# A change to a kernel

A Trainium2 kernel in Tile. Each change is traced through the code before it is run; then its result is given, and at the end why.

## The inputs

From the reference program:

~~~python
kernel_name = 'mk_seq_preln_d2_jaxref_r4_9938b0'
~~~

The reference program's inputs, by name, type and shape:

~~~text
L0_attn_x: float32 [4, 1024, 256]
L0_attn_W_qkv: float32 [256, 768]
L0_attn_W_out: float32 [256, 256]
L0_ffn_gate_w: float32 [256, 8]
L0_ffn_gate_b: float32 [8]
L0_ffn_rw1: float32 [8, 256, 512]
L0_ffn_rb1: float32 [8, 512]
L0_ffn_rw2: float32 [8, 256, 512]
L0_ffn_rb2: float32 [8, 512]
L0_ffn_rw3: float32 [8, 512, 256]
L0_ffn_rb3: float32 [8, 256]
L0_ffn_sw1: float32 [2, 256, 512]
L0_ffn_sb1: float32 [2, 512]
L0_ffn_sw2: float32 [2, 256, 512]
L0_ffn_sb2: float32 [2, 512]
L0_ffn_sw3: float32 [2, 512, 256]
L0_ffn_sb3: float32 [2, 256]
L1_attn_wq: float32 [256, 256]
L1_attn_bq: float32 [256]
L1_attn_wk: float32 [256, 256]
L1_attn_bk: float32 [256]
L1_attn_wv: float32 [256, 256]
L1_attn_bv: float32 [256]
L1_attn_wo: float32 [256, 256]
L1_attn_bo: float32 [256]
L1_attn_gamma: float32 [256]
L1_attn_beta: float32 [256]
L1_ffn_gate_w: float32 [256, 8]
L1_ffn_experts: float32 [8, 256, 256]
~~~

## The kernel

This version passes the check below. Parts that the changes do not touch are left out, as marked.

~~~python
from contextlib import ExitStack
import concourse.bass as bass
import concourse.tile as tile
from concourse import mybir
from concourse._compat import with_exitstack
from concourse.masks import make_identity
F32 = mybir.dt.float32
F32R = mybir.dt.float32r
BF16 = mybir.dt.bfloat16
I32 = mybir.dt.int32
U32 = mybir.dt.uint32
AF = mybir.ActivationFunctionType
ALU = mybir.AluOpType
AX = mybir.AxisListType
PSUM = bass.MemoryType.PSUM
P = 128
D = 256
NB = 4
S = 1024
NT = NB * S // P
UT = 4
UN = UT * P
NU = NT // UT
H = 16
DH = 16
WIN = 64
# ... lines 27 to 29 left out
CAP = S // E
EPS = 1e-5
CLIP = 1e-6
NEG = -1e30
@with_exitstack
def two_layers(
    ctx: ExitStack,
    tc: tile.TileContext,
    x_in: bass.AP,
    w_qkv: bass.AP,
    w_out: bass.AP,
    gate0_w: bass.AP,
    gate0_b: bass.AP,
    rw1: bass.AP,
    rb1: bass.AP,
    rw2: bass.AP,
    rb2: bass.AP,
    rw3: bass.AP,
    rb3: bass.AP,
    sw1: bass.AP,
    sb1: bass.AP,
    sw2: bass.AP,
    sb2: bass.AP,
    sw3: bass.AP,
    sb3: bass.AP,
    wq: bass.AP,
    bq: bass.AP,
    wk: bass.AP,
    bk: bass.AP,
    wv: bass.AP,
    bv: bass.AP,
    wo: bass.AP,
    bo: bass.AP,
    gamma: bass.AP,
    beta: bass.AP,
    gate1_w: bass.AP,
    experts: bass.AP,
    out: bass.AP,
):
    nc = tc.nc
    mm = nc.tensor.matmul
    in_turn = []
    def on_tensor(do, *args, **kw):
        if not in_turn:
            return do(*args, **kw)
        with ExitStack() as behind:
            for ins in in_turn[1:]:
                behind.enter_context(tc.issue_after(ins))
            done = do(*args, **kw)
        in_turn[1:] = [done.ins]
        return done
    def mm_on(*args, **kw):
        return on_tensor(nc.tensor.matmul, *args, **kw)
    def turn_on(*args, **kw):
        return on_tensor(nc.tensor.transpose, *args, **kw)
    const = ctx.enter_context(tc.tile_pool(name="const", bufs=1))
    small = ctx.enter_context(tc.tile_pool(name="small", bufs=3))
    work = ctx.enter_context(tc.tile_pool(name="work", bufs=3))
    banks = ctx.enter_context(ExitStack())
    sets = {}
    def open_banks(**sizes):
        banks.close()
        sets.clear()
        for name, n in sizes.items():
            sets[name] = banks.enter_context(
                tc.tile_pool(name=f"ps_{name}", bufs=n, space=PSUM)
            )
    def open_pairs():
        open_banks(two=3, acc=1, misc=1)
    def two_banks():
        return sets["two"].tile([P, 1024], F32, tag="two", name="two")
    def lone_bank(name: str):
        name = name if name in sets else "one"
        return sets[name].tile([P, 512], F32, tag=name, name=name)
    def bank_pair():
        if "one" in sets:
            return [lone_bank("one") for _ in range(2)]
        two = two_banks()
        return [two[:, :512], two[:, 512:]]
    def acc_bank():
        return lone_bank("acc")
    def misc_bank():
        return lone_bank("misc")
    open_banks(one=8)
    def one_bank():
        turns.append(0)
        return acc_bank() if len(turns) % 2 else misc_bank()
    turns = []
    x_rows = x_in.rearrange("b s d -> (b s) d")
    out_rows = out.rearrange("b s d -> (b s) d")
    x_t = []
    for i in range(NT):
        xt = const.tile([P, D], F32, tag=f"x{i}", name=f"x{i}")
        nc.sync.dma_start(out=xt, in_=x_rows[i * P : (i + 1) * P, :])
        x_t.append(xt)
    ident = const.tile([P, P], F32, tag="ident", name="ident")
    make_identity(nc, ident)
    eps_t = const.tile([P, 1], F32, tag="eps", name="eps_t")
    nc.vector.memset(eps_t, EPS)
    dsel = const.tile([P, P], F32, tag="dsel", name="dsel")
    nc.gpsimd.memset(dsel, 0.0)
    nc.gpsimd.affine_select(
        out=dsel,
        in_=dsel,
        compare_op=ALU.not_equal,
        fill=1.0,
        base=-DH,
        pattern=[[-32, 4], [0, 32]],
        channel_multiplier=1,
    )
    minus_row = const.tile([P, 1], F32, tag="minus_row", name="minus_row")
    nc.vector.tensor_reduce(minus_row, dsel, AX.X, ALU.max, negate=True)
    mv_all = const.tile([P, NT, 2], F32, tag="mv_all", name="mv_all")
    rstd_all = const.tile([P, NT], F32, tag="rstd_all", name="rstd_all")
    def note(i: int):
        st = small.tile([P, 6], F32, tag="st", name="st")
        nc.vector.bn_stats(st, x_t[i])
        nc.vector.bn_aggr(mv_all[:, i, :], st)
    def roots(i0: int, i1: int):
        std = small.tile([P, NT], F32, tag="std", name="std")
        nc.scalar.activation(std[:, i0:i1], mv_all[:, i0:i1, 1], AF.Sqrt, bias=eps_t)
        nc.vector.reciprocal(rstd_all[:, i0:i1], std[:, i0:i1])
    def normalise(*args, **kw):
        for _ in normalise_steps(*args, **kw):
            pass
    def normalise_steps(
        u: int, xnT, base: int, each=None, into=None, bank=one_bank
    ):
        for j in range(UT):
            i = u * UT + j
            xn = into(i) if into else work.tile([P, D], F32, tag="xn", name="xn")
            nc.vector.tensor_scalar(
                xn, x_t[i], mv_all[:, i, 0:1], rstd_all[:, i : i + 1], ALU.subtract, ALU.mult
            )
            if each is not None:
                each(i, xn)
            tp = bank()
            for kc in range(2):
                nc.tensor.transpose(tp[:, kc * P : (kc + 1) * P], xn[:, kc * P : (kc + 1) * P], ident)
            nc.scalar.copy(
                xnT[:, :, (i - base) * P : (i - base + 1) * P],
                tp[:, : 2 * P].rearrange("p (k t) -> p k t", k=2),
            )
            yield
    with ExitStack() as lc:
# ... lines 175 to 181 stand in the diff
        )
        wqk_t = []
        with tc.tile_pool(name="a0_raw", bufs=1) as rpool:
            for n in range(2):
                w_raw = rpool.tile([P, 2, D], F32, name=f"w_raw{n}")
                nc.scalar.dma_start(
                    out=w_raw,
                    in_=w_qkv[:, n * D : (n + 1) * D].rearrange("(k p) e -> p k e", p=P),
                )
                w_t = wpool.tile([P, 2, D], F32, name=f"wqk_t{n}")
                for kc in range(2):
                    for j in range(2):
                        half = slice(j * P, (j + 1) * P)
                        (nc.vector if j else nc.gpsimd).tensor_copy(
                            w_t[:, kc, half].rearrange("p (r g d) -> p g r d", r=4, d=DH),
                            w_raw[:, kc, half].rearrange("p (g r d) -> p g r d", r=4, d=DH),
                        )
                wqk_t.append(w_t)
        wo_t = wpool.tile([P, 2, D], F32, name="wo0_t")
        nc.scalar.dma_start(out=wo_t, in_=w_out.rearrange("(k p) e -> p k e", p=P))
        behind_f = wpool.tile([P, WIN], F32, name="behind_f")
        nc.gpsimd.memset(behind_f, 0.0)
        for h in range(2):
            rows = slice(WIN * h, WIN * h + WIN)
            nc.gpsimd.affine_select(
                out=behind_f[rows], in_=behind_f[rows], compare_op=ALU.is_ge, fill=1.0,
                base=0, pattern=[[-1, WIN]], channel_multiplier=1,
            )
        behind = wpool.tile([P, 1, WIN], I32, name="behind")
        nc.vector.tensor_copy(behind[:, 0, :], behind_f)
        low_rows = wpool.tile([P, 1], F32, name="low_rows")
        spread = wpool.tile([P, P], F32, name="spread")
        nc.gpsimd.memset(spread, 0.0)
        nc.gpsimd.affine_select(
            out=spread.rearrange("p (r c) -> p r c", r=4)[:, :, :DH],
            in_=spread.rearrange("p (r c) -> p r c", r=4)[:, :, :DH],
            compare_op=ALU.not_equal, fill=1.0,
            base=0, pattern=[[-32, 4], [-1, DH]], channel_multiplier=1,
        )
        nc.vector.tensor_reduce(low_rows, spread, AX.X, ALU.max)
        zeros = spread[:DH]
        nc.vector.memset(zeros, 0.0)
        q_buf, k_buf = [], []
        for n in range(2):
            q = wpool.tile([P, 4, S], F32, name=f"qT{n}")
            nc.vector.memset(q[:, 1::2], 0.0)
            q_buf.append(q)
            k = wpool.tile([P, 4, S], F32, name=f"kT{n}")
            k_buf.append(k)
        vals, mixed, xns = {}, {}, {}
        def centre(u: int):
            for i in range(u * UT, u * UT + UT):
                xns[i] = pool.tile([P, D], F32, tag="xn0", name="xn0", bufs=UT)
                nc.vector.tensor_scalar(
                    xns[i], x_t[i], mv_all[:, i, 0:1], rstd_all[:, i : i + 1],
                    ALU.subtract, ALU.mult,
# ... lines 238 to 244 stand in the diff
        def project(u: int):
            b, uu = divmod(u, S // UN)
            ahead = list(range((u + 1) * UT, (u + 4) * UT)) if u in (1, 4) else []
            def more():
                if ahead:
                    for t in ahead[:2]:
                        note(t)
# ... lines 252 to 259 stand in the diff
                    turn_on(tp[:, kc * P : (kc + 1) * P], xn[:, kc * P : (kc + 1) * P], ident)
                nc.scalar.copy(
# ... lines 262 to 267 stand in the diff
            q, k = q_buf[b % 2], k_buf[b % 2]
            if b < 2 and uu == 0:
                nc.vector.tensor_copy(
                    k[:, 1::2].rearrange("p (g o) s -> p g o s", o=1),
                    minus_row.unsqueeze(1).unsqueeze(1).to_broadcast([P, 2, 1, S]),
                )
            for n in range(2):
                for j in range(2):
                    ps = misc_bank()
                    for kc in range(2):
                        mm_on(
                            ps,
                            lhsT=wqk_t[n][:, kc, j * P : (j + 1) * P],
                            rhs=xnT[:, kc, :],
                            start=(kc == 0),
                            stop=(kc == 1),
                        )
                    if n:
                        nc.vector.tensor_scalar(
                            k[:, 2 * j, cols], ps, low_rows, minus_row, ALU.mult, ALU.add
                        )
                        high = pool.tile([P, UN], F32, tag="high", name="high")
                        nc.scalar.copy(high, ps)
                    else:
                        high = q[:, 2 * j, cols]
                        nc.scalar.activation(high, ps, AF.Copy, scale=DH**-0.5)
                    for r in range(4):
                        nc.sync.dma_start(
                            out=(k if n else q)[32 * r : 32 * r + DH, 2 * j + 1, cols],
                            in_=high[32 * r + DH : 32 * r + 32],
                        )
                        for g in range(2 * j, 2 * j + (1 if b < 2 else 2)) if n == 0 else ():
                            nc.sync.dma_start(
                                out=q[32 * r + DH : 32 * r + DH + 1, g, cols].rearrange(
                                    "o (a c) -> o a c", c=P
                                ),
                                in_=zeros[4 * r : 4 * r + 4],
# ... lines 305 to 336 stand in the diff
            q, k = q_buf[b % 2], k_buf[b % 2]
            scs = [misc_bank() for _ in range(4)]
            for g in range(4):
                for h in range(2):
                    own = t * P + WIN * h
                    for r in range(4):
                        rows = slice(32 * r, 32 * r + 32)
                        out = scs[r][WIN * h : WIN * h + WIN]
                        parts = (
                            [(0, k[rows, g, own - WIN : own + WIN])]
                            if own
                            else [
                                (0, k[rows, g, 0:1].to_broadcast([32, WIN])),
                                (WIN, k[rows, g, :WIN]),
                            ]
                        )
                        for n, (c, keys) in enumerate(parts):
                            mm_on(
                                out[:, g * P + c : g * P + c + keys.shape[-1]],
                                lhsT=q[rows, g, own : own + WIN],
                                rhs=keys,
                                start=(g == 0 and n == 0),
                                stop=(g == 3 and n == len(parts) - 1),
                                skip_group_check=True,
                            )
            tops[i] = small.tile([P, 4, 4], F32, tag="top0", name="top0")
            for r, sc in enumerate(scs):
                by_group = sc.rearrange("p (g o c) -> p g o c", g=4, o=2)
                nc.vector.copy_predicated(
                    by_group[:, :, 1], behind.to_broadcast([P, 4, WIN]), by_group[:, :, 0]
                )
                nc.vector.tensor_reduce(tops[i][:, r, :], by_group[:, :, 1], AX.X, ALU.max)
        def put_maxima(i: int):
            b, t = divmod(i, ST)
            ps = misc_bank()
            turn_on(ps[:H, :P], tops.pop(i).rearrange("p r g -> p (r g)"), ident)
            topT = small.tile([H, P], F32, tag="topT", name="topT")
            nc.vector.tensor_copy(topT, ps[:H, :P])
            for r in range(4):
                nc.sync.dma_start(
                    out=q_buf[b % 2][32 * r + DH : 32 * r + DH + 1, :, t * P : (t + 1) * P],
                    in_=topT[4 * r : 4 * r + 4, :],
                )
        def weigh(i: int):
            b, t = divmod(i, ST)
            q, k = q_buf[b % 2], k_buf[b % 2]
            scs = [misc_bank() for _ in range(4)]
            c = t * P
            for g in range(4):
                for h in range(2):
                    pieces = (
                        [(0, P, c + WIN * h)]
                        if h == 0 or t == 0
                        else [(0, WIN, c - WIN), (WIN, P, c + WIN)]
                    )
                    for n, (c0, c1, key) in enumerate(pieces):
                        for r in range(4):
                            rows = slice(32 * r, 32 * r + 32)
                            mm_on(
                                scs[r][WIN * h : WIN * h + WIN, g * P + c0 : g * P + c1],
                                lhsT=k[rows, g, key : key + WIN],
                                rhs=q[rows, g, c + c0 : c + c1],
                                start=(g == 0 and n == 0),
                                stop=(g == 3 and n == len(pieces) - 1),
                                skip_group_check=True,
                            )
            pt = pool.tile([P, 4, 4, 2, WIN], F32, tag="pT0", name="pT0", bufs=LAG + 2)
            for r, sc in enumerate(scs):
                nc.scalar.activation(
                    pt[:, r], sc.rearrange("p (g o c) -> p g o c", g=4, o=2), AF.Exp
                )
            for ab in range(2):
                heads = pt[:, 2 * ab : 2 * ab + 2].rearrange("p r g o c -> p (r g) o c")
                for h in range(2):
                    rows = slice(WIN * h, WIN * h + WIN)
                    for o in range(2):
                        part = heads[rows, :, o]
                        if o == h:
                            nc.gpsimd.affine_select(
                                out=part, in_=part, compare_op=ALU.is_ge, fill=0.0,
                                base=0, pattern=[[0, 8], [1, WIN]], channel_multiplier=-1,
                            )
                        elif h == 1 and t == 0:
                            nc.gpsimd.memset(part, 0.0)
                        else:
                            nc.gpsimd.affine_select(
                                out=part, in_=part, compare_op=ALU.is_ge, fill=0.0,
                                base=-1, pattern=[[0, 8], [-1, WIN]], channel_multiplier=1,
                            )
            return pt
        def sums(i: int, pt, oT_ps):
            v, w = vals.pop(i), mixed.pop(i)
            for g in range(4):
                for o in range(2):
# ... lines 431 to 437 stand in the diff
                            stop=True,
                            skip_group_check=True,
                        )
        def put_out(i: int, oT):
            ps = misc_bank()
            for g in range(4):
                turn_on(ps[:, g * P : (g + 1) * P], oT[:, g * P : (g + 1) * P], ident)
            by_head = ps.rearrange("p (h c) -> p h c", h=H)
            rec = small.tile([P, H, 1], F32, tag="rec0", name="rec0")
            nc.vector.reciprocal(rec[:, :, 0], by_head[:, :, DH])
            c = pool.tile([P, D], F32, tag="ctx", name="ctx0")
            nc.vector.tensor_tensor(
                c.rearrange("p (h d) -> p h d", h=H),
                by_head[:, :, :DH],
                rec.to_broadcast([P, H, DH]),
                ALU.mult,
            )
            yield
            ps = misc_bank()
            for kc in range(2):
                turn_on(ps[:, kc * P : (kc + 1) * P], c[:, kc * P : (kc + 1) * P], ident)
            cT = pool.tile([P, 2, P], F32, tag="cT", name="cT0")
            nc.scalar.copy(cT.rearrange("p k t -> p (k t)"), ps[:, :D])
            yield
            y_ps = misc_bank()
            for kc in range(2):
                mm_on(y_ps[:, :D], lhsT=cT[:, kc, :], rhs=wo_t[:, kc, :], start=(kc == 0), stop=(kc == 1))
            nc.vector.tensor_tensor(x_t[i], x_t[i], y_ps[:, :D], ALU.add)
            note(i)
        AHEAD = 3
        job, done, middle, late = [], [], [], []
        def more_of(steps: int):
            for _ in range(steps):
                if job and next(job[0], job) is job:
                    job.pop()
        in_turn.append("all")
        for i in range(UT):
            note(i)
        roots(0, UT)
        centre(0)
        for _ in project(0):
            pass
        for i in range(UT, 2 * UT):
            note(i)
        roots(UT, 2 * UT)
        centre(1)
        job.append(project(1))
        for i in range(AHEAD):
            maxima(i)
            more_of(3)
            put_maxima(i)
        more_of(99)
        centre(2)
        pts, oTs = {}, {}
        for i in range(NT + LAG + 3):
            last, m = i - LAG, i + AHEAD
# ... lines 494 to 523 stand in the diff
        tc.add_manual_dep(
            ins,
            other.name,
            mybir.DependencyInfo(mybir.DependencyClass.Sync, mybir.DependencyReason.DATA),
            reason="pace",
        )
    fc = ctx.enter_context(ExitStack())
    fpool = fc.enter_context(tc.tile_pool(name="f1_w", bufs=1))
    fdram = fc.enter_context(tc.tile_pool(name="f1_d", bufs=1, space=bass.MemoryType.DRAM))
    GB = 2
    GE = GB * E
    TB = S // P
    GT = GB * TB
    gw1 = fpool.tile([P, 2, E], F32, name="gw1")
    nc.sync.dma_start(out=gw1, in_=gate1_w.rearrange("(k p) e -> p k e", p=P))
    expert_no_i = fpool.tile([P, E], I32, name="expert_no_i")
    nc.gpsimd.iota(expert_no_i, pattern=[[1, E]], base=0, channel_multiplier=0)
    expert_no = fpool.tile([P, 1, E], F32, name="expert_no")
    nc.vector.tensor_copy(expert_no[:, 0, :], expert_no_i)
    first_slot = fpool.tile([P, 1, E], F32, name="first_slot")
    nc.vector.tensor_scalar(first_slot, expert_no, float(CAP), -1.0, ALU.mult, ALU.add)
    place1_i = fpool.tile([P, 1], I32, name="place1_i")
    nc.gpsimd.iota(place1_i, pattern=[[0, 1]], base=1, channel_multiplier=1)
    place1 = fpool.tile([P, 1], F32, name="place1")
    nc.vector.tensor_copy(place1, place1_i)
    gates = fpool.tile([P, NT, E], F32, name="gates")
    xn_d = [fdram.tile([S, D], F32, name=f"xn_d{b}") for b in range(NB)]
    y_d = [fdram.tile([E * CAP + 1, D], F32, name=f"y_d{b}") for b in range(NB)]
    rank_d = [fdram.tile([S * E, 1], F32, name=f"rank_d{b}") for b in range(GB)]
    none = fpool.tile([P, S * E // P], F32, name="none")
    nc.gpsimd.memset(none, 0.0)
    for b in range(GB):
        nc.gpsimd.dma_start(out=rank_d[b].rearrange("(p n) o -> p (n o)", p=P), in_=none)
    for b in range(NB):
        nc.gpsimd.dma_start(
            out=y_d[b][E * CAP :, :].rearrange("o (p n) -> (o p) n", p=4), in_=none[:4, :]
        )
    ones1 = fpool.tile([P, P], F32, name="ones1")
    nc.gpsimd.memset(ones1, 1.0)
    ffn0 = ExitStack()
    with ExitStack() as lc:
        wpool = ffn0.enter_context(tc.tile_pool(name="f0_w", bufs=1))
        spool = ffn0.enter_context(tc.tile_pool(name="f0_s", bufs=2))
        pool = ffn0.enter_context(tc.tile_pool(name="f0", bufs=2))
        f0pool = pool
        SPARE = 4
        kept = ExitStack()
        kpool = kept.enter_context(tc.tile_pool(name="f0_k", bufs=1))
        xnT = wpool.tile([P, 2, NT * P], F32, name="xnT_f0")
        dram = fc.enter_context(tc.tile_pool(name="f0_d", bufs=1, space=bass.MemoryType.DRAM))
        NE = E + 2
        BT = 2 * P
        NTILE = 2 * NT + E - 1
        PAIRS = (NTILE - E - 1) // 2
        NBLK = NTILE - PAIRS
        order = []
        for n in range(PAIRS):
            order.append((2 * n, 2, n))
            if (n + 1) * (NBLK - PAIRS) // PAIRS > n * (NBLK - PAIRS) // PAIRS:
                n = PAIRS + n * (NBLK - PAIRS) // PAIRS
                order.append((PAIRS + n, 1, n))
        xs_d = dram.tile([NTILE * P, D], F32, name="xs_d")
        ys_d = dram.tile([NTILE * P, D], F32, name="ys_d")
        gw = wpool.tile([P, 2, E], F32, name="gw")
        nc.sync.dma_start(out=gw, in_=gate0_w.rearrange("(k p) e -> p k e", p=P))
        gb = wpool.tile([P, E], F32, name="gb")
        nc.gpsimd.dma_start(out=gb, in_=gate0_b.partition_broadcast(P))
        sb3_b = wpool.tile([P, D], F32, name="sb3_b")
        for k in range(2):
            t = pool.tile([P, D], F32, tag="yr0", name="sb3_k", bufs=7)
            nc.gpsimd.dma_start(out=t, in_=sb3[k].partition_broadcast(P))
            if k == 0:
                nc.gpsimd.tensor_scalar(sb3_b, t, 0.5, None, ALU.mult)
            else:
                nc.gpsimd.tensor_scalar(t, t, 0.5, None, ALU.mult)
                nc.gpsimd.tensor_tensor(sb3_b, sb3_b, t, ALU.add)
        down_i = wpool.tile([P, E], I32, name="down_i")
        nc.gpsimd.iota(down_i, pattern=[[-1, E]], base=E, channel_multiplier=0)
        down = wpool.tile([P, 1, E], F32, name="down")
        nc.vector.tensor_copy(down[:, 0, :], down_i)
# ... lines 604 to 629 left out
        def gate(u: int):
            ps = one_bank()
            for j in range(UT):
                i = u * UT + j
                for kc in range(2):
                    mm(
                        ps[:, j * E : (j + 1) * E],
                        lhsT=xnT[:, kc, i * P : (i + 1) * P],
# ... lines 638 to 690 left out
        def shared_steps(e: int, weights, u: int):
            w1_t, w2_t, w3_t = weights
            cols = slice(u * UN, (u + 1) * UN)
            glu = f0pool.tile([P, NF, UN], F32, tag="glu", name="glu")
            for f in range(NF):
                ps = two_banks()
                for n, w_t in enumerate((w1_t, w2_t)):
                    for kc in range(2):
                        mm(
                            ps[:, n * 512 : (n + 1) * 512],
                            lhsT=w_t[:, kc, f * P : (f + 1) * P],
                            rhs=xnT[:, kc, cols],
# ... lines 703 to 705 left out
                act = f0pool.tile([P, UN], F32, tag="act", name="act", bufs=3)
                nc.scalar.activation(act, ps[:, :512], AF.Silu, bias=bT[0][:, f, e : e + 1])
                done = nc.vector.scalar_tensor_tensor(
# ... lines 709 to 711 left out
            for jp in range(UT // 2):
                ps = one_bank()
                for jj in range(2):
                    j = 2 * jp + jj
                    for f in range(NF):
                        mm(
                            ps[:, jj * D : (jj + 1) * D],
# ... lines 719 to 723 left out
                for jj in range(2):
                    i = u * UT + 2 * jp + jj
                    done = nc.vector.scalar_tensor_tensor(
                        x_t[i],
                        ps[:, jj * D : (jj + 1) * D],
# ... lines 729 to 749 left out
        for u in range(NU):
            normalise(u, xnT, 0, into=kept_rows)
# ... lines 752 to 767 left out
            if u % 2 == 0:
                shared(E, first, next(due))
# ... lines 770 to 774 left out
        ps = one_bank()
# ... lines 776 to 928 left out
        def up(xbT, ws, nt: int, n: int):
# ... lines 930 to 932 left out
            for f0 in range(0, NF, fs):
                ps = two_banks()
                for m, w_t in enumerate(ws[:2]):
                    for ff in range(fs):
                        f = f0 + ff
                        for kc in range(2):
                            mm_on(
# ... lines 940 to 963 left out
        def down(glu, w3_t, b3_t, t0: int, nt: int):
            ps = one_bank()
            for a in range(nt):
                for f in range(NF):
                    mm_on(
# ... lines 969 to 987 left out
        last = None
        for m, (t0, nt, n) in enumerate(order):
# ... lines 990 to 995 left out
            if last:
                down(*last)
            last = glu, ws[2], b3_t, t0, nt
        down(*last)
# ... lines 1000 to 1003 left out
    def gate_steps(i0: int, i1: int, bank, lag: int):
# ... lines 1005 to 1037 left out
        ps = bank()
        for j, xT in enumerate(xTs):
            for kc in range(2):
                mm_on(
# ... lines 1042 to 1055 left out
    def share_steps(g: int, bank, lag: int):
        mine = gates[:, g * GT : (g + 1) * GT, :]
        by_seq = mine.rearrange("p (b t) e -> p b t e", b=GB)
        for _ in range(8):
# ... lines 1060 to 1064 left out
            mm_on(
# ... lines 1066 to 1109 left out
        ps = bank()
# ... lines 1111 to 1122 left out
    def choose_halves(g: int, bank, chosen, after, pool, parts: int = 2):
# ... lines 1124 to 1147 left out
        last = []
        def behind(do, *args, **kw):
            with ExitStack() as order:
                for ins in last:
                    order.enter_context(tc.issue_after(ins))
                last[:] = [do(*args, **kw).ins]
# ... lines 1154 to 1215 left out
    def turned(xgs, pool):
        ps = one_bank()
        for h, xg in enumerate(xgs):
            for kc in range(2):
                c = (2 * h + kc) * P
                nc.tensor.transpose(ps[:, c : c + P], xg[:, kc * P : (kc + 1) * P], ident)
        xgT = pool.tile([P, 4, P], F32, tag="xgT", name="xgT", bufs=3)
        nc.scalar.copy(xgT.rearrange("p k t -> p (k t)"), ps)
        return xgT
    def experts_on(g: int, xgs, pool, w_all):
# ... lines 1226 to 1245 left out
        last = None
        for m in range(GE // 2 + 1):
            if m < GE // 2:
                xgT = turned(xgs[2 * m : 2 * m + 2], pool)
            if m:
                product(m - 1, last)
            last = xgT
    def half_experts(g: int, part: int, m: int, xgs, pool, w_all):
        slot_gate = chosen[g, part][0]
        with ExitStack() as order:
            if part:
                order.enter_context(tc.issue_after(newest["ranks"]))
            xgT = turned(xgs, pool)
        ps = two_banks()
# ... lines 1260 to 1329 left out
    with ExitStack() as lc:
        wpool = lc.enter_context(tc.tile_pool(name="a1_w", bufs=1, side="right"))
        apool = lc.enter_context(tc.tile_pool(name="a1_e", bufs=2, side="right"))
        dram = lc.enter_context(tc.tile_pool(name="a1_d", bufs=2, space=bass.MemoryType.DRAM))
        HN = S // H
        HU = UN // HN
# ... lines 1336 to 1338 left out
        wv_t = wpool.tile([P, 2, D], F32, name="wv_t")
        nc.sync.dma_start(out=wv_t, in_=wv.rearrange("(k p) e -> p k e", p=P))
        wqk_t = []
        for n, w in enumerate((wq, wk)):
# ... lines 1343 to 1345 left out
            nc.vector.tensor_scalar(
                w_t.rearrange("p k (d c) -> p k d c", c=H),
                w_raw.rearrange("p k (c d) -> p k d c", d=DH),
                1.0 if n else DH**-0.5, None, ALU.mult,
# ... lines 1350 to 1352 left out
        for n, b in enumerate((bq, bk)):
            nc.sync.dma_start(
                out=b_raw[2 * n : 2 * n + 2].rearrange("g (d c) -> g d c", c=H),
                in_=b.rearrange("(c g d) -> g d c", g=2, c=H),
            )
        ps = one_bank()
# ... lines 1359 to 1361 left out
        nc.vector.tensor_scalar(b_col[:, :2], b_col[:, :2], DH**-0.5, None, ALU.mult)
        bv_b = wpool.tile([P, 1, 8, DH], F32, name="bv_b")
        for c2 in range(2):
            nc.sync.dma_start(
                out=bv_b[64 * c2 : 64 * c2 + 64, 0],
                in_=bv.rearrange("(k c d) -> c k d", c=2, d=DH)[c2].partition_broadcast(64),
            )
        HR = 4 * DH
# ... lines 1370 to 1384 left out
        halves, vals, normed = {}, {}, {}
        newest = {}
        def project(u: int):
            xnT = normed[u] = apool.tile([P, 2, UN], F32, tag="xnT", name="xnT_a1", bufs=1)
            for jp in range(UT // 2):
                xns = []
                for i in (u * UT + 2 * jp, u * UT + 2 * jp + 1):
# ... lines 1392 to 1398 left out
                ps = misc_bank()
# ... lines 1400 to 1403 left out
                nc.scalar.copy(
                    xnT[:, :, 2 * jp * P : 2 * (jp + 1) * P],
# ... lines 1406 to 1409 left out
            for n, w_t in enumerate(wqk_t):
                ps = bank_pair()
                for g in range(2):
                    for kc in range(2):
                        mm_on(
                            ps[g],
                            lhsT=w_t[:, kc, g * P : (g + 1) * P],
                            rhs=xnT[:, kc, :],
# ... lines 1418 to 1420 left out
                split = apool.tile([P, 2, 2, UN], F32R, tag="split", name="split")
# ... lines 1422 to 1429 left out
                d = dram.tile([HU, 2, DH, H, HN], F32, tag=f"halves{n}", name=f"halves{n}")
# ... lines 1431 to 1438 left out
        def values(u: int):
            xnT = normed.pop(u)
            v_t = pool.tile([P, HU, 8, 32], F32, tag="v_t", name="v_t")
            nc.gpsimd.memset(v_t.rearrange("p h k c -> p (h k) c")[:, :, DH:], 1.0)
            for hq in range(HU // 4):
                ps = misc_bank()
                for hh in range(4):
                    t0 = (4 * hq + hh) * HN
                    for kc in range(2):
                        for c2 in range(2):
                            mm_on(
                                ps[64 * c2 : 64 * c2 + 64, hh * P : (hh + 1) * P],
                                lhsT=xnT[:, kc, t0 : t0 + HN],
                                rhs=wv_t[:, kc].rearrange("p (k c d) -> p c k d", c=2, d=DH)[:, c2],
# ... lines 1453 to 1455 left out
                nc.vector.tensor_tensor(
                    v_t[:, 4 * hq : 4 * hq + 4, :, :DH],
                    ps.rearrange("p (h k d) -> p h k d", k=8, d=DH),
                    bv_b.to_broadcast([P, 4, 8, DH]),
# ... lines 1460 to 1462 left out
            vals[u] = v_t
        def load(p: int):
            u, i = divmod(p, UT)
            q_st, k_st = q_ring[p % RING].bitcast(F32), k_ring[p % RING].bitcast(F32)
            for hh in range(2):
# ... lines 1468 to 1470 left out
                for m in range(2):
                    row = HR * hh + 2 * DH * m
                    nc.sync.dma_start(out=q_st[row : row + 2 * DH], in_=q_d)
                    for row in (row, row + DH):
                        nc.sync.dma_start(
                            out=k_st[row : row + DH], in_=k_d[DH * m : DH * m + DH]
                        )
        def maxima(p: int, j: int, kk: int, tops):
            q_st, k_st = q_ring[p % RING], k_ring[p % RING]
            if "one" in sets and kk:
# ... lines 1481 to 1484 left out
            for hh in range(2):
                rows = slice(HR * hh, HR * hh + HR)
                mm_on(
# ... lines 1488 to 1493 left out
            if whole:
                last = nc.vector.tensor_reduce(tops[:, :, j, kk], whole[0], AX.X, ALU.max)
            else:
                for hh in range(2):
                    last = nc.vector.tensor_reduce(
                        tops[:, hh, j, kk : kk + 1], sc[hh], AX.X, ALU.max
                    )
            newest["vector"] = last.ins
        def max_rows(p: int, tops):
# ... lines 1503 to 1506 left out
            ps = misc_bank()
# ... lines 1508 to 1523 left out
        def scores(p: int, k: int, rp: int):
# ... lines 1525 to 1527 left out
            for top in range(2):
                for hh in range(2):
                    rows = slice(HR * hh, HR * hh + HR)
                    mm_on(
# ... lines 1532 to 1543 left out
        def sums(p: int, k: int, hh: int, pts, oT_ps):
            n = 2 * p + hh
            for r in range(4):
                newest["tensor"] = mm_on(
                    oT_ps[32 * r : 32 * r + 32, hh * D : (hh + 1) * D],
                    lhsT=vals[n // HU][:, n % HU, k, :],
# ... lines 1550 to 1555 left out
        def put_out(i: int, oT):
            ps = misc_bank()
            for g in range(4):
                turn_on(
                    ps[:, g * P : (g + 1) * P], oT[:, g].rearrange("p h n -> p (h n)"), ident
                )
            by_chunk = ps.rearrange("p (g r c) -> p r g c", g=4, r=4)
            rec = small.tile([P, 4, 4, 1], F32, tag="rec1", name="rec1")
            nc.vector.reciprocal(rec[:, :, :, 0], by_chunk[:, :, :, DH])
            c = pool.tile([P, D], F32, tag="ctx", name="ctx")
            nc.vector.tensor_tensor(
                c.rearrange("p (r g d) -> p r g d", r=4, g=4),
                by_chunk[:, :, :, :DH],
                rec.to_broadcast([P, 4, 4, DH]),
                ALU.mult,
            )
            yield 1
            yield 0
            ps = misc_bank()
            for kc in range(2):
                turn_on(ps[:, kc * P : (kc + 1) * P], c[:, kc * P : (kc + 1) * P], ident)
            cT = pool.tile([P, 2, P], F32, tag="cT", name="cT")
            nc.scalar.copy(cT.rearrange("p k t -> p (k t)"), ps[:, :D])
            yield 1
            yield 0
            y_ps = misc_bank()
            for kc in range(2):
                mm_on(y_ps[:, :D], lhsT=cT[:, kc, :], rhs=wo_t[:, kc, :], start=(kc == 0), stop=(kc == 1))
            y = pool.tile([P, D], F32, tag="y", name="y", bufs=5)
            nc.vector.tensor_scalar(
                y, x_t[i], mv_all[:, i, 0:1], rstd_all[:, i : i + 1], ALU.subtract, ALU.mult
            )
            nc.gpsimd.tensor_tensor(y, y, bo_b, ALU.add)
            nc.vector.tensor_tensor(y, y, y_ps[:, :D], ALU.add)
            ys.append(y)
            yield 1
            if i in TOGETHER:
                tail = finish(i + 1 - len(ys), list(ys))
                ys.clear()
                between.append(tail)
        def finish(i0: int, ys):
# ... lines 1597 to 1626 left out
            gating.append(gate_steps(i0, i0 + n, misc_bank, 2 if lag else 0))
            if i0 + n == GT:
                gating.append(share_steps(0, misc_bank, 2))
                gating.append(then(lambda: sort.append(
                    choose_steps(0, misc_bank, chosen, chose)
# ... lines 1632 to 1658 left out
        AHEAD = 12
        KT = 8
        outs, projects, between, gating, sort, aside = [], [], [], [], [], []
        def step(jobs) -> int:
            while jobs:
                did = next(jobs[0], None)
                if did is not None:
                    return did
                jobs.pop(0)
# ... lines 1668 to 1680 left out
        def maxima_step(m: int, kk: int):
# ... lines 1682 to 1687 left out
            if j == KT - 1 and kk == 1:
                if "one" in sets:
                    noted.append(p)
                else:
                    max_rows(p, top_parts.pop(p))
# ... lines 1693 to 1705 left out
        def take(lag: int):
            while len(landing) > lag:
                i, k, yr = landing.pop(0)
# ... lines 1709 to 1729 left out
        def stacks():
# ... lines 1731 to 1739 left out
            for m in range(AHEAD):
# ... lines 1741 to 1749 left out
        for u in range(NU - SPARE, NU):
            for done in shared_steps(E + 1, second, u):
# ... lines 1752 to 1754 left out
                for _ in range(0 if n <= 3 else 2 if n % 3 else 1):
                    fetch(*next(to_fetch), done)
                if n > 1:
                    next(beside, None)
                if n > 12:
                    next(beside, None)
# ... lines 1761 to 1784 left out
        before, oT_ps = None, None
        open_banks(one=5, two=1, acc=1)
        in_turn.append("all")
        for s in range(NP * KT + 1):
# ... lines 1789 to 1799 left out
            if k == 1:
                oT_ps = acc_bank()
# ... lines 1802 to 1804 left out
            for half in range(2 if p < NP else 0):
                pts.append(scores(p, k, half))
                maxima_step(s + AHEAD, half)
            for half in range(2 if s else 0):
                sums(*divmod(s - 1, KT), half, before, oT_ps)
            for n in due:
                max_rows(n, top_parts.pop(n))
# ... lines 1812 to 1814 left out
            if k == 0 and s:
                oT = work.tile([P, 4, 2, HN], F32, tag="oT", name="oT1", bufs=2)
                nc.scalar.copy(
                    oT.rearrange("p g h n -> p h g n"),
                    oT_ps.rearrange("p (h g n) -> p h g n", h=2, g=4),
                )
                outs.append(put_out(p - 1, oT))
# ... lines 1822 to 1827 left out
    with ExitStack() as lc:
# ... lines 1829 to 1863 left out
        for _ in range(4):
            next(choose)
        experts_on(0, xgs0, pool, w_all)
        for _ in range(8):
            next(choose)
        src_row = sources(read_ranks(), GT)
        rest = iter([(b, t) for b in range(GB) for t in range(TB)])
        def some_back(n: int):
            with tc.issue_after(newest["rows"]):
                for _ in range(n):
                    b, t = next(rest)
# ... lines 1875 to 1894 left out
        while not ready:
            next(choose)
# ... lines 1897 to 1899 left out
        for m in range(0, E, 2):
# ... lines 1901 to 1903 left out
            next(choose)
# ... lines 1905 to 1950 left out
def kernel(**inputs):
# ... lines 1952 to 1958 left out
    for name in _INS:
        a = _np.ascontiguousarray(inputs[name])
        arrays[f"in_{name}_dram"] = a
        args.append(nc.dram_tensor(f"in_{name}_dram", a.shape, _mybir.dt.from_np(a.dtype), kind="ExternalInput").ap())
    for i, (shape, dtype) in enumerate(_OUTS):
        dt = _mybir.dt.from_np(_np.dtype(dtype))
        args.append(nc.dram_tensor(f"out_{i}_dram", shape, dt, kind="ExternalOutput").ap())
# ... lines 1966 to 1970 left out
~~~

## The check

Each version is built for the chip and then run in the instruction-level simulator with its race detector on. The run must end, and the outputs must be finite and agree with the reference within bounds. A version can fail by a data race, a semaphore race, a deadlock, NaN or inf, wrong values, a read of memory that it has not written, or a refusal by the build. The simulator fills memory that was never written with NaN and refuses most reads of bytes that still belong to an earlier tile. Tile gives a tile its slot at its first write; tiles of one tag take their slots in the order in which the code first writes them, while other ready work may be reordered; a deadlock over slots is found when the kernel is built. The race detector takes semaphore waits and drains, with what follows from them, as order. Queue order serves between TensorE's matmuls and transposes, except in the row-tile case below; on another engine it does not order a compute instruction's write after an earlier compute instruction's read, whatever the distance. It also counts as data races, when nothing orders them, two engines on one PSUM bank and 32-partition quadrant, reads included; two matmuls from different row tiles of one tiling mode into one bank and quadrant; and two Pool instructions in which different Q7 cores both read or both write the same 16 partitions, the cores being counted from each operand's start partition. A wait on an engine's compute instruction covers its earlier compute instructions. Most reads of SBUF or PSUM bytes last written under another tensor's name are refused, padding included.

## Change 1, to the kernel above

~~~diff
--- before.py
+++ after.py
@@ -175,7 +175,7 @@
         wpool = lc.enter_context(tc.tile_pool(name="a0_w", bufs=1))
         pool = lc.enter_context(tc.tile_pool(name="a0", bufs=2))
         ST = S // P
-        LAG = 1
+        LAG = 2
         wv_t = wpool.tile([P, 2, D], F32, name="wv0_t")
         nc.scalar.dma_start(
             out=wv_t, in_=w_qkv[:, 2 * D :].rearrange("(k p) e -> p k e", p=P)
@@ -238,7 +238,7 @@
                 )
         def mixed_of(i: int):
             if i not in mixed:
-                mixed[i] = pool.tile([P, H, 32], F32, tag="w0", name="w0", bufs=11)
+                mixed[i] = pool.tile([P, H, DH + 1], F32, tag="w0", name="w0", bufs=13)
                 if i % ST == 0:
                     nc.gpsimd.memset(mixed[i][WIN:], 0.0)
             return mixed[i]
@@ -252,8 +252,8 @@
                     del ahead[:2]
                     if not ahead:
                         roots((u + 1) * UT, (u + 4) * UT)
-            xnT = pool.tile([P, 2, UN], F32, tag="xnT", name="xnT_a0", bufs=1)
-            for j in range(UT):
+            xnT = pool.tile([P, 2, UN], F32, tag="xnT", name="xnT_a0")
+            def turned(j: int):
                 xn = xns.pop(u * UT + j)
                 tp = misc_bank()
                 for kc in range(2):
@@ -262,6 +262,31 @@
                     xnT[:, :, j * P : (j + 1) * P],
                     tp[:, : 2 * P].rearrange("p (k t) -> p k t", k=2),
                 )
+            def valued(j: int):
+                i = u * UT + j
+                ps = misc_bank()
+                for kc in range(2):
+                    mm_on(
+                        ps[:, :D],
+                        lhsT=xnT[:, kc, j * P : (j + 1) * P],
+                        rhs=wv_t[:, kc, :],
+                        start=(kc == 0),
+                        stop=(kc == 1),
+                    )
+                v = pool.tile([P, H, DH + 1], F32, tag="v0", name="v0", bufs=12)
+                nc.gpsimd.memset(v[:, :, DH:], 1.0)
+                nc.vector.tensor_copy(
+                    v[:, :, :DH], ps[:, :D].rearrange("p (h d) -> p h d", d=DH)
+                )
+                vals[i] = v
+                nc.sync.dma_start(out=mixed_of(i)[:WIN], in_=v[:WIN])
+                if (i + 1) % ST:
+                    nc.sync.dma_start(out=mixed_of(i + 1)[WIN:], in_=v[WIN:])
+            for j in range(UT + 1):
+                if j < UT:
+                    turned(j)
+                if j:
+                    valued(j - 1)
                 more()
                 yield
             cols = slice(uu * UN, (uu + 1) * UN)
@@ -305,32 +330,6 @@
                             )
                     more()
                     yield
-            for jp in range(UT // 2):
-                ps = misc_bank()
-                for jj in range(2):
-                    j = 2 * jp + jj
-                    for kc in range(2):
-                        mm_on(
-                            ps[:, jj * D : (jj + 1) * D],
-                            lhsT=xnT[:, kc, j * P : (j + 1) * P],
-                            rhs=wv_t[:, kc, :],
-                            start=(kc == 0),
-                            stop=(kc == 1),
-                        )
-                for jj in range(2):
-                    i = u * UT + 2 * jp + jj
-                    v = pool.tile([P, H, 32], F32, tag="v0", name="v0", bufs=10)
-                    nc.gpsimd.memset(v[:, :, DH:], 1.0)
-                    nc.vector.tensor_copy(
-                        v[:, :, :DH],
-                        ps[:, jj * D : (jj + 1) * D].rearrange("p (h d) -> p h d", d=DH),
-                    )
-                    vals[i] = v
-                    nc.sync.dma_start(out=mixed_of(i)[:WIN], in_=v[:WIN])
-                    if (i + 1) % ST:
-                        nc.sync.dma_start(out=mixed_of(i + 1)[WIN:], in_=v[WIN:])
-                more()
-                yield
         tops = {}
         def maxima(i: int):
             b, t = divmod(i, ST)
@@ -431,7 +430,7 @@
                     for r in range(4):
                         c = g * P + o * WIN
                         mm_on(
-                            oT_ps[32 * r : 32 * r + 32, c : c + WIN],
+                            oT_ps[32 * r : 32 * r + DH + 1, c : c + WIN],
                             lhsT=(v if o else w)[:, 4 * g + r, :],
                             rhs=pt[:, r, g, o, :],
                             start=True,
@@ -494,30 +493,31 @@
             if i % UT == 0 and i // UT + 2 < NU:
                 more_of(99)
                 job.append(project(i // UT + 2))
+            steps = ((1, 1, 1), (1, 1, 1), (1, 1, 0), (1, 0, 0))[i % UT]
             if i < NT:
                 pts[i] = weigh(i)
+            if late:
+                next(late.pop(), None)
+            more_of(steps[0])
             if m < NT:
                 maxima(m)
+            if AHEAD <= m - 1 < NT:
+                put_maxima(m - 1)
+            if last - 1 in oTs:
+                middle.append(put_out(last - 1, oTs.pop(last - 1)))
+                next(middle[0])
+            more_of(steps[1])
             if 0 <= last < NT:
                 oT_ps = acc_bank()
                 sums(last, pts.pop(last), oT_ps)
                 oTs[last] = work.tile([P, 512], F32, tag="oT", name="oT0", bufs=2)
                 nc.scalar.copy(oTs[last], oT_ps)
+            more_of(steps[2])
             if middle:
                 next(middle[0])
                 late.append(middle.pop())
-            more_of(1)
-            if AHEAD <= m - 1 < NT:
-                put_maxima(m - 1)
             if i % UT == 3 and i // UT + 3 < NU:
                 centre(i // UT + 3)
-            if last - 1 in oTs:
-                middle.append(put_out(last - 1, oTs.pop(last - 1)))
-                next(middle[0])
-            more_of(1)
-            if late:
-                next(late.pop(), None)
-            more_of((1, 1, 0, 0)[i % UT])
         in_turn.clear()
         open_pairs()
     def paced(ins, other):
~~~

### Trace

1. The hunks, in order.
- `LAG` goes from 1 to 2: `pT0` gets `bufs=LAG + 2` = 4, the main loop runs `NT + LAG + 3` trips, and `last = i - 2`.
- Tag `w0`: shape `[P, H, 32]` becomes `[P, H, DH + 1]`, bufs 11 to 13.
- Tag `xnT`: `bufs=1` is dropped, so the pool's 2 applies; the transpose loop becomes `turned(j)`.
- New `valued(j)`: one PSUM bank per token tile, tag `v0` of `[P, H, 17]` with bufs 12, two DMAs into `mixed_of`; the loop has 5 yields instead of 4.
- The old value block at the end of `project` goes, with its 2 yields.
- `sums`: the matmul output shrinks from `oT_ps[32r : 32r + 32]` to `oT_ps[32r : 32r + 17]`.
- The main loop is reordered, with step counts `steps`; `nc.scalar.copy(oTs[last], oT_ps)` keeps its text.

2. SBUF space, bytes per partition. `pT0` is 4·4·2·64·4 = 8192, one more slot: +8192. `xnT` is 2·512·4 = 4096, one more: +4096. `w0` goes from 11·2048 = 22528 to 13·1088 = 14144, and `v0` from 10·2048 = 20480 to 12·1088 = 13056. Net: 12288 − 8384 − 7424 = −3520. The total falls, so space is not a fault.

3. Steps of `project`. Yields are now 5 + 4 = 9, and a tenth `next` ends the job. `steps` sums to 3 + 3 + 2 + 1 = 9 over four trips, and `more_of(99)` drains the rest before the next `job.append`. For u = 1, `ahead` holds 12 tiles and `more()` takes 2 each call, so `roots(8, 20)` is traced at the sixth call. Before the loop `more_of(99)` finishes `project(1)` ahead of `centre(2)`. For u = 4, appended at i = 8, the sixth step falls in i = 9, and `centre(5)` comes at i = 11. The roots precede their readers.

4. Are keys and queries traced before `maxima(m)` reads them? `project(2)` starts at i = 0, and its nine steps are done by `steps[0]` of i = 3. Tile 8 is first needed as m = 8 at i = 5. `project(u)` in general ends in trip 4(u − 2) + 3 and is needed from trip 4u − 3. That closes.

5. Does `project` overwrite `q_buf` while the earlier batch reads it? u = 4 (b = 2, uu = 0) writes `q_buf[0]` columns 0..511 from i = 9. `weigh(7)`, the last reader for b = 0, is traced at i = 7. u = 5 starts at i = 12. The writes follow the reads in trace order, and Tile places the waits.

6. Slots of `v0` and `w0`. In `project(u)`, started at i0 = 4(u − 2), step 2 is `valued(0)`, step 3 `valued(1)`, steps 4 and 5 fall in trip i0 + 1. At i = 0: tiles 0..7 are live, `valued` adds 8 and 9; at i = 1 it adds 10 and 11; `sums(0)` comes at i = 2. That is 12 live, equal to `bufs=12`. At i = 4, step 2 adds tile 12 before `sums(2)`: live 2..12, 11 tiles. Step 3 adds 13 after `sums(2)`. At i = 5, tiles 14 and 15 come before `sums(3)`: live 3..15, which is 13 tiles.

7. Check of that count. At i = 5, `more_of(steps[0])` is step 4, `valued(2)`, tile 14; `more_of(steps[1])` is step 5, `valued(3)`, tile 15. Both precede `sums(3, ...)` in that trip. Released so far: `sums(0)` at i = 2, `sums(1)` at i = 3, `sums(2)` at i = 4. So the trace holds 16 − 3 = 13 tiles of `v0` against 12 slots. Tile 15's first write, `nc.gpsimd.memset(v[:, :, DH:], 1.0)`, needs the slot of tile 3, freed by `sums(3)`.

8. Can `sums(3)` run before tile 15 gets its slot? Its matmuls are chained by `on_tensor` behind every earlier TensorE instruction, including the matmuls of `valued(3)`. Those write `ps` and read `xnT` and `wv_t`; they do not touch `v`. So TensorE passes them without the slot. `sums(3)` needs `pts[3]` (traced at i = 3), `vals[3]`, `mixed[3]` and one bank from `acc_bank()`. With `open_banks(one=8)` both bank names map to tag `one` with 8 slots. The only bank stuck is the `ps` of `valued(3)`, whose reader `tensor_copy` waits for `v`. The other banks drain without tile 15, so `sums` gets a bank. Ready work may be reordered, so the memset and copy can be placed after `sums(3)`. No cycle forms.

9. `w0`: at i = 1, `valued` for tile 11 touches `mixed_of(12)`: 0..12 is 13, equal to `bufs=13`. At i = 5, tile 15 has `(i + 1) % ST == 0`, so live is 3..15, 13. At i = 9, tile 19 adds 20 with `sums(6)` done: 7..20 is 14, one over, freed by `sums(7)` on the same argument as step 8. Both halves of each tile are written: `[:WIN]` by its own DMA, `[WIN:]` by the previous tile's DMA or the memset when `i % ST == 0`.

10. Operand legality in `sums`. `lhsT=(v if o else w)[:, 4 * g + r, :]` is now `[128, 17]` fp32 at element offset 17·h, element-aligned. The output starts at partition 0, 32, 64 or 96, as the column tile requires. Column `DH` of `v` holds the ones, so row 32r + 16 is the denominator that `by_head[:, :, DH]` reads. A build refusal has no printed cause.

11. Who writes all of `oT_ps` before it is read? `sums` loops g 0..3, o 0..1, r 0..3, columns `c = g * P + o * WIN`, covering 0..511. Partitions written: 0..16, 32..48, 64..80, 96..112. Partitions 17..31, 49..63, 81..95 and 113..127 are written by nothing under this tile. The Trainium skill, "PSUM — Partial Sum Buffer", states that `first_mm` clears bits and not data, and that inactive partitions of a written quadrant keep their data. The reader is `nc.scalar.copy(oTs[last], oT_ps)`, over all 128 partitions and 512 columns. Before the change 32 rows per quadrant covered everything.

12. What those rows hold. `oT_ps = acc_bank()` takes a slot of tag `one`. Before `sums(0)` at i = 2, `project(0)`, `project(1)`, five calls of `maxima` and three of `weigh` have taken far more than 8 banks. The `scs` tiles of `maxima` and `weigh` write both halves `WIN * h`, all 128 partitions. So 60 partitions of the slot still hold an earlier tile's bytes when the copy reads them. The check refuses such a read, padding included, although `put_out` later uses only `by_head[:, :, :DH]` and column `DH`.

13. Reordered output stages. `put_out(last - 1)` is started after `oTs[last - 1]` was made in the trip before; its second step comes later in the same trip, its third through `late` in the next trip. For last = 31 (i = 33) these fall at i = 34 and 35, inside `range(37)`. `pT0` holds at most three live tiles of four.

14. Weighing. The slot overruns of steps 7 and 9 could show as a build deadlock if the scheduler could not defer the writes, but steps 8 and 9 find no cycle. The read in steps 11 and 12 is certain on every schedule, at the first `nc.scalar.copy(oTs[last], oT_ps)`, trip i = 2. The forecast is that the build succeeds and the run stops there on a read of PSUM bytes that belong to an earlier tile.

Verdict before the run: it reads memory that it has not written, or goes out of bounds (chance of passing: 4 in 100).

### Result

The version read memory that it had not written, or went out of bounds.

~~~text
RuntimeError: Attempt to read data for psum tensor one_1082 (id: 77) accessed memory that's potentially conflicting with
  - one_945 (line 103, id: 69)
~~~

## Trying a fix

Steps 11 and 12 found this: `one_1082` (id 77) is the `oT_ps` bank copied whole, and `one_945` (line 103, id 69) is the earlier tile whose bytes remain in rows 17 to 31 of each quadrant. All 32 rows need writing.

~~~diff
--- before.py
+++ after.py
@@ -239,5 +239,5 @@
         def mixed_of(i: int):
             if i not in mixed:
-                mixed[i] = pool.tile([P, H, DH + 1], F32, tag="w0", name="w0", bufs=13)
+                mixed[i] = pool.tile([P, H + 1, DH + 1], F32, tag="w0", name="w0", bufs=13)
                 if i % ST == 0:
                     nc.gpsimd.memset(mixed[i][WIN:], 0.0)
@@ -274,8 +274,9 @@
                         stop=(kc == 1),
                     )
-                v = pool.tile([P, H, DH + 1], F32, tag="v0", name="v0", bufs=12)
+                v = pool.tile([P, H + 1, DH + 1], F32, tag="v0", name="v0", bufs=12)
                 nc.gpsimd.memset(v[:, :, DH:], 1.0)
+                nc.gpsimd.memset(v[:, H, :DH], 1.0)
                 nc.vector.tensor_copy(
-                    v[:, :, :DH], ps[:, :D].rearrange("p (h d) -> p h d", d=DH)
+                    v[:, :H, :DH], ps[:, :D].rearrange("p (h d) -> p h d", d=DH)
                 )
                 vals[i] = v
@@ -431,6 +432,8 @@
                         c = g * P + o * WIN
                         mm_on(
-                            oT_ps[32 * r : 32 * r + DH + 1, c : c + WIN],
-                            lhsT=(v if o else w)[:, 4 * g + r, :],
+                            oT_ps[32 * r : 32 * r + 32, c : c + WIN],
+                            lhsT=(v if o else w).rearrange("p h d -> p (h d)")[
+                                :, (4 * g + r) * (DH + 1) : (4 * g + r) * (DH + 1) + 32
+                            ],
                             rhs=pt[:, r, g, o, :],
                             start=True,
~~~

Each weight slice takes 32 adjacent columns; head 15 ends at 287 of 289, and the padding is set and carried by the DMAs. Extra output rows stay finite and unused. Rounding each tile to 1184 bytes adds 2400, leaving the total 1120 below the old one. The remaining risk is the slot waits of steps 6 to 9, or a race in the reordered stages that the refused read hid. Chance of passing: 82 in 100.

The patched version passed the check.

The run confirms that the bank is defined wherever the copy reads it, and that space, slot waits and the reordered stages hold in the simulator; the patched version was not run on a chip. The patch cures the fault, because the rows are written under the bank's own name. It gives up the 17-row output and a little of the narrower `v0` and `w0`; the rest of the change stays.

## Why change 1 failed

The deciding rule comes from the check: most reads of bytes last written under another tensor's name are refused, padding included. In the passing kernel the 32-row output of `sums` protected the same copy. The message names no instruction, so the copy of tile 0 at i = 2 is likely the reader.

On a chip, likely only the checker objects (not run on a chip). The stale rows turn into columns 17..31 of each head, and `put_out` reads only `:DH` and `DH`. How a transpose treats non-finite stale data is left open here.

The trace in hindsight. Step 11 decided it, finding the unwritten partitions under a full-bank copy; step 12 tied them to a reused slot.

Step 12 is false in "five calls of `maxima`". There are six: tiles 0, 1 and 2 before the loop, then m = 3, 4 and 5, the last traced ahead of `sums(0)` at i = 2. The conclusion stands.

Step 8 rested on the scheduler deferring writes. The failing version got past the build, which settles that no slot deadlock forms there. The overruns of steps 7 and 9 (13 `v0` tiles on 12 slots, 14 `w0` tiles on 13) also stand in the patched version, which passed.

To carry over. When a change narrows the partitions or columns that a matmul writes into a pooled PSUM tile, check every reader of that tile against the new extent. A whole-tile copy then reads bytes left by the slot's earlier tile, or bytes that were never written.
